# A change to a kernel

A Trainium2 kernel in raw Bass. Each change is traced through the code before it is run; then its result is given, and at the end why.

## The inputs

From the reference program:

~~~python
kernel_name = 'mk_conv_attn_hybrid_d4_conv_nchw1024_r4_e5d30c'
~~~

The reference program's inputs, by name, type and shape:

~~~text
x: float32 [8, 256, 16, 16]
L0_conv_theta_w: float32 [128, 256]
L0_conv_theta_b: float32 [128]
L0_conv_phi_w: float32 [128, 256]
L0_conv_phi_b: float32 [128]
L0_conv_g_w: float32 [128, 256]
L0_conv_g_b: float32 [128]
L0_conv_wz_w: float32 [256, 128]
L0_conv_wz_b: float32 [256]
L0_conv_bn_gamma: float32 [256]
L0_conv_bn_beta: float32 [256]
L1_conv_w1: float32 [64, 256, 1, 1]
L1_conv_peg_w: float32 [64, 1, 3, 3]
L1_conv_peg_b: float32 [64]
L1_conv_w2: float32 [64, 64, 3, 3]
L1_conv_w3: float32 [256, 64, 1, 1]
L1_conv_bn1_g: float32 [64]
L1_conv_bn1_b: float32 [64]
L1_conv_bn1_m: float32 [64]
L1_conv_bn1_v: float32 [64]
L1_conv_bn2_g: float32 [64]
L1_conv_bn2_b: float32 [64]
L1_conv_bn2_m: float32 [64]
L1_conv_bn2_v: float32 [64]
L1_conv_bn3_g: float32 [256]
L1_conv_bn3_b: float32 [256]
L1_conv_bn3_m: float32 [256]
L1_conv_bn3_v: float32 [256]
L2_attn_w_in: float32 [256, 768]
L2_attn_b_in: float32 [768]
L2_attn_w_out: float32 [256, 256]
L2_attn_b_out: float32 [256]
L2_ffn_weight: float32 [256, 256]
L3_attn_w_q: float32 [256, 256]
L3_attn_w_k: float32 [256, 256]
L3_attn_w_v: float32 [256, 256]
L3_attn_w_o: float32 [256, 256]
L3_ffn_We: float32 [8, 256, 256]
L3_ffn_be: float32 [8, 256]
L3_ffn_Wr: float32 [8, 256]
L3_ffn_br: float32 [8]
L3_ffn_Wo: float32 [256, 256]
L3_ffn_bo: float32 [256]
~~~

## The kernel

This version passes the check below. Parts that the changes do not touch are left out, as marked.

~~~python
from contextlib import ExitStack
import concourse.bass as bass
from concourse import mybir
F32 = mybir.dt.float32
BF16 = mybir.dt.bfloat16
I32 = mybir.dt.int32
ALU = mybir.AluOpType
ACT = mybir.ActivationFunctionType
AX = mybir.AxisListType
P = 128
BATCH, CH, IMG = 8, 256, 16
PIX = IMG * IMG
TOK = BATCH * PIX
NC2 = CH // P
INTER = 128
POOLED = PIX // 4
QUART = TOK // 4
WID = 64
PAD = IMG + 2
HEADS, DH = 16, 16
GROUPS = 4
EXPERTS = 8
SLOT = 32
QMAX = 2.0 ** 15 - 1.0
MIN_ABS = 1e-12
# ... lines 26 to 28 left out
EPS = 1e-5
MASKED = -1e30
QUARTERS = (2, 0, 3, 1)
def columns(*fields):
    at, out = 0, {}
    for name, width in fields:
        out[name] = (at, width)
        at += width
    return out, at
FIX, FIX_N = columns(("ident", P), ("ones", P), ("stack", P), ("tie", 2 * EXPERTS),
                     ("low_half", 1), ("half_sign", 1), ("half_shift", 1), ("minus_half", 2))
FIXB, FIXB_N = columns(("ident", P), ("tri0", 4 * P), ("tri1", 2 * P))
# ... lines 41 to 45 left out
QUANT = W1["peg_b"][0]
WT, WT_N = columns(("in0", NC2 * 3 * CH), ("out0", NC2 * CH), ("in1", NC2 * 3 * CH), ("out1", NC2 * CH),
                   ("tern", NC2 * CH), ("bv0", CH), ("bo0", CH), ("bq0", NC2), ("bk0", NC2))
WM, WM_N = columns(("We", NC2 * EXPERTS * CH), ("Wr", NC2 * EXPERTS), ("Wo", NC2 * CH), ("be", CH), ("bo", NC2),
                   ("br", 2 * EXPERTS))
UNITS = 3 * GROUPS
RING = 6
OUT_LEAD = 0
BODY = 12
PT_RING = 6
STACKS = 3
LAG = 6
PARTS_OF_MAX = 2
Q_PARTS = (0, 0, 1, 1, 0, 2)
K_PARTS = (0, 1, 0, 1, 2, 0)
STACK = DH * len(Q_PARTS)
MAX_ROWS = PARTS_OF_MAX * HEADS // GROUPS
MAX_AT, BIAS_AT = STACK, STACK + MAX_ROWS
BIAS_ROWS = 6
def attention():
    out = [("S", u, u) for u in range(UNITS)]
    out += [("MS", g, 3 * g + 2) for g in range(GROUPS)]
    out += [("M", g, 3 * g + 4) for g in range(GROUPS)]
    out += [("X", u, u + LAG) for u in range(UNITS)]
    out += [("O0", g, 3 * g + LAG + 3) for g in range(GROUPS)]
    out += [("O1", g, 3 * g + LAG + 4) for g in range(GROUPS)]
    out += [("OX", g, 3 * g + LAG + 6) for g in range(GROUPS)]
    return out
LONG = ("V", "PR", "FF", "E")
FLOW = {
    0: (("LNa", 0, 0, -21), ("LNb", 0, 0, -19), ("XB", 0, 0, -17), ("T", 0, 0, -18), ("Q", 0, 0, -16),
        ("SPLIT", 0, 0, -15), ("K", 0, 0, -15), ("SPLIT", 0, 1, -14), ("LOAD", 0, 0, -11), ("LOAD", 0, 1, -10),
        ("V", 0, 0, -10), ("PAD", 0, 0, -9), ("AT", 0, 0, 22), ("PR", 0, 0, 23), ("LNa", 1, 0, 24), ("LNb", 1, 0, 25),
        ("T", 1, 0, 27), ("FF", 1, 0, 29)),
    2: (("LNa", 2, 0, -21), ("LNb", 2, 0, -19), ("T", 2, 0, -18), ("Q", 2, 0, -16),
        ("SPLIT", 2, 0, -15), ("K", 2, 0, -15), ("SPLIT", 2, 1, -14), ("LOAD", 2, 0, -11), ("LOAD", 2, 1, -10),
        ("V", 2, 0, -10), ("AT", 2, 0, 22), ("PR", 2, 0, 23),
        ("LNa", 3, 0, 24), ("LNb", 3, 0, 25), ("T", 3, 0, 26), ("R", 3, 0, 27), ("RT", 3, 0, 27),
        ("RT", 3, 1, 28), ("RT", 3, 2, 29), ("RT", 3, 3, 30), ("GT", 3, 0, 31),
        ("GB", 3, 0, 32), ("E", 3, 0, 33), ("E", 3, 1, 34), ("E", 3, 2, 35), ("E", 3, 3, 36), ("E", 3, 4, 37),
        ("E", 3, 5, 39), ("E", 3, 6, 40), ("E", 3, 7, 41), ("CT", 3, 0, 43), ("FO", 3, 0, 45)),
}
BODIES = [(0, b) for b in range(BATCH)] + [(2, b) for b in range(BATCH)]
def body(stage, batch):
    return BODIES.index((stage - stage % 2, batch))
def in_order(engines):
    out = []
    for at, (s, b) in enumerate(BODIES):
        for k, (kind, n, step) in enumerate(attention()):
            group = 0 if engines == "tensor" or kind in ("S", "MS", "M") else 2
            out.append(((BODY * at + step, group, 0, -at, k), (kind, s, b, n)))
        for k, (kind, stage, n, step) in enumerate(FLOW[s]):
            place = (step, 1) if engines == "tensor" else (step + 1, 1) if kind in LONG else (step, 2)
            out.append(((BODY * at + place[0], place[1], 1, -at, k), (kind, stage, b, n)))
    return [piece for _, piece in sorted(out)]
JOBS = ("S", "M", "X", "OX", "T", "Q", "K", "V", "AT", "PR", "FF", "R", "GT", "GB", "E", "CT", "FO")
SETTLED = {"LNa": 2, "MS": 1, "OX": 1, "R": 1, "RT": 3, "E": 1}
def settled(piece):
    return SETTLED.get(piece[0], 0) + (piece[0] == "RT" and piece[3] == 3)
def signals(piece, bank):
    kind, n = piece[0], piece[3]
    out = []
    if kind in JOBS:
        out += [(f"bank_full{bank}", 1), (f"bank_drained{bank}", 1)]
    if kind == "O1":
        out += [(f"bank_full{6 + n % 2}", 1), (f"bank_drained{6 + n % 2}", 1)]
    if kind in SETTLED:
        out.append(("dve_step", settled(piece)))
    out += {"LNa": [("var_ready", 1), ("rstd_ready", 1)], "LNb": [("xn_ready", 1)], "XB": [("x_biased", 1)],
            "MS": [("max_split", 1)], "PAD": [("padded", 3)] if piece[2] < STACKS else [], "FO": [("out_stored", 16)],
            "Q": [("first_ready0", 1)], "K": [("first_ready1", 1)],
            "SPLIT": [(f"second_ready{n}", 1), (f"third_ready{n}", 1), (f"parts_stored{n}", 16)],
            "LOAD": [(f"stack_loaded{n}", 16 * (len(Q_PARTS) + (piece[1] == 0 and n == 0)))],
            "R": [("router_shifted", 1)], "RT": {0: [("router_exp", 1)], 3: [("gates_ready", 1)]}.get(n, [])}.get(kind, [])
    return out
class Counts:
    def __init__(self):
        self.bank, self.after, self.total = {}, {}, {}
        jobs = 0
        for p in in_order("tensor"):
            if p[0] in JOBS:
                self.bank[p] = jobs % RING
                jobs += 1
            self.add(p, [(name, k) for name, k in signals(p, self.bank.get(p)) if name.startswith("bank")])
        for p in in_order("others"):
            self.add(p, [(name, k) for name, k in signals(p, self.bank.get(p)) if not name.startswith("bank")])
    def add(self, piece, signalled):
        for name, k in signalled:
            self.total[name] = self.total.get(name, 0) + k
            self.after[piece, name] = self.total[name]
COUNTS = Counts()
def build(nc, x_in, fix_in, fixb_in, bias_in, w0_in, w1_in, wt_in, wm_in, parts_dram, out):
    ctx = ExitStack()
    with ctx:
        def sb(name, shape, dt=F32, c=ctx):
            return c.enter_context(nc.sbuf_tensor(name, shape, dt))
        def sem(name):
            return ctx.enter_context(nc.semaphore(name))
        ps = ctx.enter_context(nc.psum_tensor("ps", [P, 8, 512], F32))
# ... lines 145 to 148 left out
        X = sb("X", [P, 2 * BATCH, CH])
        def F(name, lo=0, n=None):
            at, w = FIX[name]
            return fix[:, at + lo:at + lo + (w - lo if n is None else n)]
        def FB(name, lo=0, n=None):
            at, w = FIXB[name]
            return fixb[:, at + lo:at + lo + (w - lo if n is None else n)]
        def T(name, lo=0, n=None):
            at, w = WT[name]
            return wt[:, at + lo:at + lo + (w - lo if n is None else n)]
        def M(name, lo=0, n=None):
            at, w = WM[name]
            return wm[:, at + lo:at + lo + (w - lo if n is None else n)]
        fix_loaded = sem("fix_loaded")
        fixb_loaded = sem("fixb_loaded")
# ... lines 164 to 171 left out
        with ExitStack() as c1:
            def eb(name, shape, dt=F32):
                return sb(name, shape, dt, c1)
# ... lines 175 to 213 left out
            def A0(name, lo_=0, n=None):
                a_, w_ = W0[name]
                return w0[:, a_ + lo_:a_ + lo_ + (w_ - lo_ if n is None else n)]
            def A1(name, lo_=0, n=None):
                a_, w_ = W1[name]
                return w1[:, a_ + lo_:a_ + lo_ + (w_ - lo_ if n is None else n)]
            cols = iter(range(112))
            def col(n=1):
                c = [next(cols) for _ in range(n)]
                return small[:, c[0]:c[0] + n]
# ... lines 224 to 309 left out
                def z_deviation(o):
                    pool.wait_ge(z_var, o + 1)
                    pool.tensor_tensor(z_rstd[:, o:o + 1], z_ve[:, o:o + 1], F("minus_half", 0, 1), ALU.pow)\
                        .then_inc(z_pow, 1)
                def add_x(o, n):
                    q = QUARTERS[n]
                    pool.wait_ge(z_scaled, 4 * o + n + 1)
                    x_ = x1[:, o, q * QUART:(q + 1) * QUART]
                    pool.tensor_tensor(x_, x_, xc[:, o, q * QUART:(q + 1) * QUART], ALU.add).then_inc(x1_by_pool, 1)
# ... lines 319 to 377 left out
                def all_max(k, ready):
                    pe.wait_ge(max_ready, ready)
                    pe.matmul(ps[:, 7, 0:P], gmax[k].broadcast_to([P, P]), F("ident"), start=True, stop=True)\
                      .then_inc(max_rows, 1)
# ... lines 382 to 440 left out
                def z_to_sbuf(o, q):
                    act.wait_ge(z_done, 4 * o + q + 1)
                    act.activation(z[:, o, q * QUART:(q + 1) * QUART], ps[:, (6 + 4 * o + q) % 8, :], ACT.Identity,
                                   bias=A0("wz_b", o, 1)).then_inc(z_out, 1)
                def scale_z(o, n):
                    sl = slice(QUARTERS[n] * QUART, (QUARTERS[n] + 1) * QUART)
                    act.wait_ge(z_affine, o + 1)
                    act.activation(x1[:, o, sl], z[:, o, sl], ACT.Identity, scale=z_a[:, o:o + 1],
                                   bias=z_b[:, o:o + 1]).then_inc(z_scaled, 1)
# ... lines 450 to 489 left out
            def _(dve):
                steps = [0]
                def settle(ins):
                    steps[0] += 1
                    ins.then_inc(dve_done, 1)
                    dve.wait_ge(dve_done, steps[0])
# ... lines 496 to 519 left out
                def quantised(name, dst):
                    a_, n_ = W1[name]
                    m_, s_ = qbits[:, a_:a_ + n_], qsign[:, a_:a_ + n_]
                    return dve.tensor_tensor(dst, m_, s_, ALU.mult)
# ... lines 524 to 538 left out
                    op = dve.tensor_scalar(dwq[:, tap, :], F("stack"), pegq[:, tap:tap + 1], None, ALU.mult)
# ... lines 540 to 567 left out
                def stats_of(o, quarters):
                    for q in quarters:
                        dve.wait_ge(z_out, 4 * o + q + 1)
                        op = dve.bn_stats(zst[:, o, q, :], z[:, o, q * QUART:(q + 1) * QUART])
                    return op
                def variance(o):
                    settle(dve.bn_aggr(zmv[:, o, :], zst[:, o].rearrange("p a n -> p (a n)")))
                    dve.tensor_scalar(z_ve[:, o:o + 1], zmv[:, o, 1:2], EPS, None, ALU.add).then_inc(z_var, 1)
                def affine_z(o):
                    c = slice(o, o + 1)
                    dve.wait_ge(z_pow, o + 1)
                    settle(dve.tensor_tensor(z_a[:, c], z_rstd[:, c], A0("gamma", o, 1), ALU.mult))
                    settle(dve.tensor_tensor(z_t[:, c], z_a[:, c], zmv[:, o, 0:1], ALU.mult))
                    dve.tensor_tensor(z_b[:, c], A0("beta", o, 1), z_t[:, c], ALU.subtract).then_inc(z_affine, 1)
                def add_x(o, n):
                    q = QUARTERS[n]
                    dve.wait_ge(z_scaled, 4 * o + n + 1)
                    x_ = x1[:, o, q * QUART:(q + 1) * QUART]
                    settle(dve.tensor_tensor(x_, x_, xc[:, o, q * QUART:(q + 1) * QUART], ALU.add))
                def max_x(o, n):
                    q = QUARTERS[n]
                    if n % 2 == 0:
                        dve.wait_ge(x1_by_pool, 2 * o + n // 2 + 1)
                    return dve.tensor_reduce(maxes[0][:, 4 * o + n:4 * o + n + 1], x1[:, o, q * QUART:(q + 1) * QUART],
                                             AX.X, ALU.max, apply_absolute_value=True)
# ... lines 593 to 609 left out
                def scale_of(k, n, acc_scale=None):
                    dve.wait_ge(max_rows, k + 1)
                    settle(dve.tensor_reduce(top[k], ps[:, 7, 0:P], AX.X, ALU.max))
                    if acc_scale is not None:
                        settle(dve.tensor_tensor(scl[k], top[k], acc_scale, ALU.mult))
                        settle(dve.tensor_scalar(scl[k], scl[k], MIN_ABS, 1.0 / QMAX, ALU.max, ALU.mult))
                    else:
                        settle(dve.tensor_scalar(scl[k], top[k], MIN_ABS, 1.0 / QMAX, ALU.max, ALU.mult))
                    settle(dve.reciprocal(isc[k], scl[k]))
                    if acc_scale is not None:
                        settle(dve.tensor_tensor(fac[k], isc[k], acc_scale, ALU.mult))
                    dve.tensor_tensor(facn[k], fac[k], F("low_half"), ALU.mult).then_inc(scale_ready, 1)
                def affine_of(k):
                    if k == 3:
                        settle(dve.tensor_scalar(aff_a[2], inv_g[2], scl[k], None, ALU.mult))
                    else:
                        settle(dve.tensor_tensor(aff_a[k - 1], inv_g[k - 1], scl[k], ALU.mult))
# ... lines 627 to 667 left out
                for q in range(4):
                    sl = slice(q * QUART, (q + 1) * QUART)
                    for o in range(NC2):
                        n = 2 * q + o
                        dve.wait_ge(conv_done, 12 + n + 1)
                        dve.scalar_tensor_tensor(pre[:, o, sl], ps[:, (4 + n) % 8, :], aff_a[2][:, o:o + 1], x1[:, o, sl],
                                                 ALU.mult, ALU.add).then_inc(res_added, 1)
                for n in range(1, 8, 2):
                    dve.wait_ge(tok_done, n + 1)
                    dve.tensor_copy(X[:, 2 * n:2 * n + 2, :].rearrange("p a n -> p (a n)"), ps[:, (4 + n) % 8, :])\
                       .then_inc(tok_out_dve, 1)
        with ExitStack() as c2:
            def lb(name, shape, dt=F32):
                return sb(name, shape, dt, c2)
            xn = lb("xn", [P, 2, 2, CH])
# ... lines 683 to 693 left out
            QS = lb("QS", [P, STACKS, HEADS, PIX], BF16)
            KS = lb("KS", [P, STACKS, HEADS, PIX], BF16)
            V = lb("V", [P, STACKS, 2, HEADS, SLOT])
            nmax = lb("nmax", [P, 2, GROUPS, 2, 4])
            nparts = lb("nparts", [P, 2, 2, PARTS_OF_MAX, 4], BF16)
            PT = lb("PT", [P, PT_RING, 512])
            OT = lb("OT", [P, 2, PIX])
            oinv = lb("oinv", [P, 2, 2, 4])
            attn = lb("attn", [P, 2, CH])
            attnT = lb("attnT", [P, NC2, PIX])
            lg = lb("lg", [P, 6, 2, EXPERTS])
            l1 = lb("l1", [P, 3, 2])
            gate = lb("gate", [P, 2, EXPERTS])
            gateT = lb("gateT", [EXPERTS, 2, P])
            acc = lb("acc", [P, 2, CH])
            accT = lb("accT", [P, NC2, PIX])
            res = lb("res", [P, 2, NC2, PIX])
            sems = {name: sem(name) for name in COUNTS.total}
            prepared = sem("prepared")
            bias_loaded = sem("bias_loaded")
            asked = {}
            def wait(eng, name, piece, less=0):
                value = COUNTS.after.get((piece, name)) if piece else None
                if value is not None and value - less > asked.get((id(eng), name), 0):
                    asked[id(eng), name] = value - less
                    eng.wait_ge(sems[name], value - less)
            def bank_number(piece):
                if piece is None:
                    return None
                return 6 + piece[3] % 2 if piece[0] == "O1" else COUNTS.bank.get(piece)
            def full(eng, piece):
                wait(eng, f"bank_full{bank_number(piece)}", piece)
            def drained(eng, piece, less=0):
                wait(eng, f"bank_drained{bank_number(piece)}", piece, less)
            def bank(piece):
                return ps[:, COUNTS.bank[piece], :]
            def drain(piece):
                return sems[f"bank_drained{COUNTS.bank[piece]}"]
            def flat(ap):
                return ap.rearrange("p a n -> p (a n)")
            def which(stage):
                return stage % 2
            def normT(stage, batch):
                return xnT3[:, batch % 2] if stage == 3 else xnT[:, which(stage)]
            def before(piece, by=1):
                return piece[0], piece[1], piece[2] - by, piece[3]
            def previous(kind, stage, batch, n, by=1):
                at = body(stage, batch) - by
                if at < 0:
                    return None
                s, b = BODIES[at]
                return kind, s + stage % 2, b, n
            def stack(stage, batch):
                return body(stage, batch) % STACKS
            def earlier_unit(kind, stage, batch, n, by, per):
                return previous(kind, stage, batch, (n - by) % per, (by - n + per - 1) // per)
            def rows_of(stage):
                return slice(0, BIAS_AT + (BIAS_ROWS if stage == 0 else 0))
            def sync_piece(sp, piece):
                kind, stage, batch, n = piece
                if kind == "SPLIT":
                    wait(sp, f"stack_loaded{n}", previous("LOAD", stage, batch, n))
                    wait(sp, f"third_ready{n}", piece)
                    sp.dma_start(parts_dram[n].rearrange("r (c p) n -> p (r c) n", p=P),
                                 parts[:, n].rearrange("p r c n -> p (r c) n"))\
                        .then_inc(sems[f"parts_stored{n}"], 16)
                if kind == "LOAD":
                    full(sp, previous("X", stage, batch, UNITS - 1, STACKS))
                    wait(sp, f"parts_stored{n}", ("SPLIT", stage, batch, n))
                    for c, r in enumerate((Q_PARTS, K_PARTS)[n]):
                        sp.dma_start((QS, KS)[n][DH * c:DH * (c + 1), stack(stage, batch)],
                                     parts_dram[n, r].rearrange("(h d) n -> d h n", d=DH))\
                            .then_inc(sems[f"stack_loaded{n}"], 16)
                    if stage == 0 and n == 0:
                        zeros = fixb_in[P - 1:P, FIXB["tri0"][0]:FIXB["tri0"][0] + 4 * P].bitcast(BF16)
                        sp.dma_start(QS[MAX_AT:MAX_AT + MAX_ROWS, stack(stage, batch)].rearrange("p (a h) n -> p a (h n)", h=2),
                                     zeros.unsqueeze(1).broadcast_to([MAX_ROWS, HEADS // 2, 4 * P]))\
                            .then_inc(sems[f"stack_loaded{n}"], 16)
                if kind == "FO":
                    wait(sp, "out_stored", before(piece))
                    drained(sp, piece)
                    sp.dma_start(out[OUT_LEAD + batch:OUT_LEAD + batch + 1, :, :].rearrange("b (c p) n -> p (b c) n", p=P),
                                 res[:, batch % 2]).then_inc(sems["out_stored"], 16)
            def pool_piece(pool, piece):
                kind, stage, batch, n = piece
                if kind == "LNa":
                    wait(pool, "var_ready", piece)
                    pool.tensor_tensor(rstd[:, which(stage)], ve[:, which(stage)], F("minus_half"), ALU.pow)\
                        .then_inc(sems["rstd_ready"], 1)
                if kind == "XB":
                    wait(pool, "xn_ready", ("LNb", stage, batch, 0))
                    x_ = X[:, 2 * batch:2 * batch + 2, :]
                    pool.tensor_tensor(x_, x_, T("bo0").unsqueeze(1).broadcast_to([P, 2, CH]), ALU.add)\
                        .then_inc(sems["x_biased"], 1)
                if kind == "PAD" and batch < STACKS:
                    pads = V[:, stack(stage, batch)].rearrange("p t h s -> p (t h) s")
                    done = COUNTS.after[piece, "padded"]
                    pool.memset(pads[:, :, DH + 1:], 0.0).then_inc(sems["padded"], 1)
                    pool.memset(pads[:, :, DH:DH + 1], 1.0).then_inc(sems["padded"], 1)
                    pool.wait_ge(sems["padded"], done - 1)
                    if batch == 0:
                        pool.wait_ge(fixb_loaded, 16)
                    chosen = FB("ident")[MAX_AT:MAX_AT + MAX_ROWS, MAX_AT:MAX_AT + MAX_ROWS]
                    half = MAX_ROWS // PARTS_OF_MAX
                    one_per_row = [chosen[:, r * half:(r + 1) * half].unsqueeze(1).unsqueeze(3)
                                   .broadcast_to([MAX_ROWS, GROUPS, half, PIX]) for r in range(PARTS_OF_MAX)]
                    pool.tensor_tensor(KS[MAX_AT:MAX_AT + MAX_ROWS, stack(stage, batch)]
                                       .rearrange("p (g h) n -> p g h n", h=half), *one_per_row, ALU.add)\
                        .then_inc(sems["padded"], 1)
                    pool.wait_ge(sems["padded"], done)
                if kind == "SPLIT" and (stage, batch) != (0, 0):
                    split(pool, piece)
            def split(eng, piece):
                kind, stage, batch, n = piece
                drained(eng, ("QK"[n], stage, batch, 0))
                second, third = (parts[:, n, r] for r in (1, 2))
                by_row = "p c (m n) -> p (c m) n"
                wait(eng, f"parts_stored{n}", previous(*piece))
                if (stage, batch) == (0, 0):
                    eng.tensor_copy(second, rest[:, n]).then_inc(sems[f"second_ready{n}"], 1)
                else:
                    eng.tensor_tensor(second.rearrange(by_row, n=P), rest[:, n].rearrange(by_row, n=P),
                                      F("ones").unsqueeze(1).broadcast_to([P, NC2 * 2, P]), ALU.mult)\
                       .then_inc(sems[f"second_ready{n}"], 1)
                wait(eng, f"second_ready{n}", piece)
                eng.tensor_tensor(third, rest[:, n], second, ALU.subtract).then_inc(sems[f"third_ready{n}"], 1)
            def tensor_piece(pe, piece):
                kind, stage, batch, n = piece
# ... lines 822 to 826 left out
                def turn4(src):
                    for c in range(NC2):
                        for t in range(2):
                            mm = pe.transpose(d[:, c * PIX + t * P:c * PIX + (t + 1) * P],
                                              src[:, t, c * P:(c + 1) * P], F("ident"))
                    return mm
                def rows(w, w_at, src):
                    for o in range(NC2):
                        for c in range(NC2):
                            mm = pe.matmul(d[:, o * PIX:(o + 1) * PIX],
                                           w[:, c * 3 * CH + w_at + o * P:c * 3 * CH + w_at + (o + 1) * P],
                                           src[:, c, :], start=(c == 0), stop=(c == 1))
                    return mm
                def toks(w, wstep, w_at, src, width=CH):
                    for t in range(2):
                        for c in range(NC2):
                            mm = pe.matmul(d[:, t * width:(t + 1) * width], src[:, c, t * P:(t + 1) * P],
                                           w[:, c * wstep + w_at:c * wstep + w_at + width],
                                           start=(c == 0), stop=(c == 1))
                    return mm
                if kind == "T":
                    wait(pe, "xn_ready", ("LNb", stage, batch, 0))
                    mm = turn4(xn[:, which(stage)])
                if kind in ("Q", "K", "V"):
# ... lines 851 to 857 left out
                        mm = rows(w, 0 if kind == "Q" else CH, normT(stage, batch))
                if kind == "S":
                    if n == 0:
                        if piece == ("S", *BODIES[0], 0):
                            pe.wait_ge(fixb_loaded, 16)
                            pe.wait_ge(bias_loaded, 32 * STACKS)
                        wait(pe, "padded", ("PAD", stage, batch, 0))
                        for k in range(2):
                            wait(pe, f"stack_loaded{k}", ("LOAD", stage, batch, k))
                    g, part = n // 3, n % 3
                    r = rows_of(0) if stage == 0 else slice(0, STACK)
                    if part == 0:
                        pe.matmul(d, FB("ident"), FB("tri0"), start=True, stop=False, skip_group_check=True)
# ... lines 871 to 881 left out
                if kind == "M":
                    wait(pe, "max_split", ("MS", *piece[1:]))
                    for t in range(2):
                        mm = pe.matmul(d[MAX_AT:MAX_AT + MAX_ROWS, t * P:(t + 1) * P],
# ... lines 886 to 913 left out
                if kind == "O1":
                    o = ps[:, 6 + n % 2, :]
                    drained(pe, ("X", stage, batch, 3 * n + 2))
                    for j in range(4):
                        mm = pe.matmul(o[32 * j:32 * j + 32, P:PIX], V[:, at, 1, 4 * n + j, :],
                                       PT[:, (3 * n + 2) % PT_RING, j * P:(j + 1) * P],
                                       start=False, stop=True, skip_group_check=True)
                    mm.then_inc(sems[f"bank_full{6 + n % 2}"], 1)
                if kind == "OX":
                    drained(pe, ("O1", stage, batch, n))
# ... lines 924 to 936 left out
                        mm = toks(T("tern"), CH, 0, normT(stage, batch))
                    else:
                        mm = toks(M("Wr"), EXPERTS, 0, normT(stage, batch), EXPERTS)
                if kind == "GT":
                    wait(pe, "gates_ready", ("RT", stage, batch, 3))
                    for t in range(2):
                        mm = pe.transpose(d[0:EXPERTS, t * P:(t + 1) * P], gate[:, t, :], F("ident"))
                if kind == "GB":
                    drained(pe, ("GT", stage, batch, 0))
                    for t in range(2):
                        mm = pe.matmul(d[:, t * CH:(t + 1) * CH], gateT[:, t, :], M("be")[0:EXPERTS, :],
                                       start=True, stop=True)
                if kind == "E":
# ... lines 950 to 966 left out
                if kind in JOBS:
                    mm.then_inc(sems[f"bank_full{COUNTS.bank[piece]}"], 1)
            def scalar_piece(act, piece):
                kind, stage, batch, n = piece
                par = batch % 2
                def copy_out(dst):
                    act.activation(dst, bank(piece), ACT.Copy).then_inc(drain(piece), 1)
                if kind == "T":
                    full(act, piece)
                    full(act, {3: ("E", 3, batch - 2, 7), 1: ("FF", 1, batch - 1, 0)}.get(stage, ("V", stage, batch - 1, 0)))
                    copy_out(flat(normT(stage, batch)))
                if kind in ("Q", "K"):
                    k = "QK".index(kind)
                    full(act, piece)
                    wait(act, f"parts_stored{k}", previous("SPLIT", stage, batch, k))
                    if stage == 0:
                        bias = bq_scaled if kind == "Q" else T("bk0")
                        for c in range(NC2):
                            op = act.activation(parts[:, k, 0, c, :], bank(piece)[:, c * PIX:(c + 1) * PIX], ACT.Identity,
                                                bias=bias[:, c:c + 1])
                    else:
                        op = act.activation(flat(parts[:, k, 0]), bank(piece), ACT.Copy)
                    op.then_inc(sems[f"first_ready{k}"], 1)
                if kind == "M":
                    full(act, piece)
                    act.activation(QS[MAX_AT:MAX_AT + MAX_ROWS, stack(stage, batch), 4 * n:4 * n + 4, :],
                                   bank(piece)[MAX_AT:MAX_AT + MAX_ROWS, 0:PIX].unsqueeze(1)
                                   .broadcast_to([MAX_ROWS, 4, PIX]), ACT.Copy).then_inc(drain(piece), 1)
                if kind == "X":
                    full(act, piece)
                    pt_free(act, piece)
                    act.activation(PT[:, n % PT_RING, :], bank(piece), ACT.Exp).then_inc(drain(piece), 1)
                if kind == "O1":
                    full(act, piece)
                    full(act, earlier_unit("OX", stage, batch, n, 2, GROUPS))
                    act.activation(OT[:, n % 2, :], ps[:, 6 + n % 2, 0:PIX], ACT.Copy)\
                        .then_inc(sems[f"bank_drained{6 + n % 2}"], 1)
                if kind == "AT":
                    full(act, piece)
                    full(act, ("PR", stage, batch - 1, 0))
                    copy_out(flat(attnT))
                if kind == "RT" and n == 0:
                    wait(act, "router_shifted", ("R", stage, batch, 0))
                    act.activation(lg[:, 5], lg[:, 1], ACT.Exp).then_inc(sems["router_exp"], 1)
                if kind == "GT":
                    full(act, piece)
                    act.activation(flat(gateT), bank(piece)[0:EXPERTS, 0:2 * P], ACT.Copy).then_inc(drain(piece), 1)
                if kind == "GB":
                    full(act, piece)
# ... lines 1016 to 1028 left out
            def pt_free(eng, piece):
                earlier = earlier_unit("X", *piece[1:], PT_RING, UNITS)
                if earlier:
                    full(eng, ("O1", *earlier[1:3], earlier[3] // 3))
            def vector_piece(dve, piece):
# ... lines 1034 to 1036 left out
                def settle(ins):
                    local[0] += 1
                    ins.then_inc(sems["dve_step"], 1)
                    wait(dve, "dve_step", piece, settled(piece) - local[0])
                def rows_of_x():
                    return xt[:, par] if stage == 3 else X[:, 2 * batch:2 * batch + 2, :]
                if kind in ("LNa", "LNb"):
                    m, src = which(stage), rows_of_x()
                if kind == "LNa":
# ... lines 1046 to 1054 left out
                    settle(op)
                    dve.tensor_tensor(ve[:, m], ve[:, m], mv[:, m, :, 1], ALU.add).then_inc(sems["var_ready"], 1)
                if kind == "LNb":
                    wait(dve, "rstd_ready", ("LNa", stage, batch, 0))
                    full(dve, ("T", stage, batch - 1, 0))
                    for t in range(2):
                        op = dve.tensor_scalar(xn[:, m, t, :], src[:, t, :], mv[:, m, t, 0:1], rstd[:, m, t:t + 1],
                                               ALU.subtract, ALU.mult)
                    op.then_inc(sems["xn_ready"], 1)
                if kind in ("Q", "K"):
                    k = "QK".index(kind)
                    wait(dve, f"first_ready{k}", piece)
                    wait(dve, f"third_ready{k}", previous("SPLIT", stage, batch, k))
                    if stage == 0:
                        bias = bq_scaled if kind == "Q" else T("bk0")
                        for c in range(NC2):
                            op = dve.scalar_tensor_tensor(rest[:, k, c, :], bank(piece)[:, c * PIX:(c + 1) * PIX],
                                                          bias[:, c:c + 1], parts[:, k, 0, c, :], ALU.add, ALU.subtract)
                    else:
                        op = dve.tensor_tensor(flat(rest[:, k]), bank(piece), flat(parts[:, k, 0]), ALU.subtract)
                    op.then_inc(drain(piece), 1)
                if kind == "SPLIT" and (stage, batch) == (0, 0):
                    split(dve, piece)
                if kind == "V":
                    full(dve, piece)
                    full(dve, previous("O1", stage, batch, GROUPS - 1, STACKS))
                    for t in range(2):
                        dst = V[:, stack(stage, batch), t, :, 0:DH]
                        src = bank(piece)[:, t * CH:(t + 1) * CH].rearrange("p (h d) -> p h d", d=DH)
                        if stage == 0:
# ... lines 1085 to 1096 left out
                if kind == "MS":
# ... lines 1098 to 1101 left out
                    settle(dve.tensor_copy(first, nmax[:, par, n]))
                    dve.tensor_tensor(second, nmax[:, par, n], first, ALU.subtract).then_inc(sems["max_split"], 1)
                if kind == "OX":
                    full(dve, piece)
# ... lines 1106 to 1122 left out
                m, su = l1[:, 1, :], l1[:, 2, :]
                def wide(v):
                    return v.unsqueeze(2).broadcast_to([P, 2, EXPERTS])
                def first_largest(D, one):
                    settle(dve.scalar_tensor_tensor(C, D, 0.0, F("tie").rearrange("p (t e) -> p t e", t=2),
                                                    ALU.is_equal, ALU.mult))
                    settle(dve.tensor_reduce(m, C, AX.X, ALU.max))
                    settle(dve.tensor_tensor(one, C, wide(m), ALU.is_equal))
                if kind == "R":
                    full(dve, piece)
                    dve.tensor_tensor(L, bank(piece)[:, 0:2 * EXPERTS].rearrange("p (t e) -> p t e", t=2),
                                      M("br").rearrange("p (t e) -> p t e", t=2), ALU.add).then_inc(drain(piece), 1)
                    drained(dve, piece)
                    settle(dve.tensor_reduce(l1[:, 0, :], L, AX.X, ALU.max))
                    dve.tensor_tensor(D, L, wide(l1[:, 0, :]), ALU.subtract).then_inc(sems["router_shifted"], 1)
                if kind == "RT" and n == 0:
                    wait(dve, "router_shifted", ("R", stage, batch, 0))
                    first_largest(D, one)
                if kind == "RT" and n == 1:
# ... lines 1142 to 1146 left out
                if kind == "RT" and n == 3:
                    wait(dve, "router_exp", ("RT", stage, batch, 0))
                    settle(dve.tensor_tensor(one, one, two, ALU.add))
                    settle(dve.tensor_reduce(su, E, AX.X, ALU.add))
                    settle(dve.reciprocal(m, su))
                    settle(dve.tensor_tensor(one, one, E, ALU.mult))
                    dve.tensor_tensor(gate[:], one, wide(m), ALU.mult).then_inc(sems["gates_ready"], 1)
                if kind == "E":
                    t, e = n // 4, n % 4
                    if e == 0:
                        drained(dve, ("GB", stage, batch, 0))
                    else:
                        drained(dve, ("E", stage, batch, n - 1))
                    full(dve, piece)
                    for k in range(2):
                        op = dve.scalar_tensor_tensor(acc[:, t, :], bank(piece)[:, k * CH:(k + 1) * CH],
                                                      gate[:, t, 2 * e + k:2 * e + k + 1], acc[:, t, :], ALU.mult, ALU.add)
                        if k == 0:
                            settle(op)
                    op.then_inc(drain(piece), 1)
                assert local[0] == settled(piece), piece
            with nc.Block() as block:
                @block.sync
                def _(sp):
                    for k, stacks in enumerate((QS, KS)):
                        for par in range(STACKS):
                            sp.dma_start(stacks[BIAS_AT:BIAS_AT + BIAS_ROWS, par], bias_in[:, k].bitcast(BF16))\
                              .then_inc(bias_loaded, 16)
                    for piece in in_order("others"):
                        sync_piece(sp, piece)
                    sp.wait_ge(sems["out_stored"], COUNTS.total["out_stored"])
                @block.gpsimd
                def _(pool):
                    for piece in in_order("others"):
                        pool_piece(pool, piece)
                @block.tensor
                def _(pe):
                    for piece in in_order("tensor"):
                        tensor_piece(pe, piece)
                @block.scalar
                def _(act):
                    act.wait_ge(prepared, 1)
                    for piece in in_order("others"):
                        scalar_piece(act, piece)
                @block.vector
                def _(dve):
                    dve.wait_ge(wt_loaded, 16)
                    dve.tensor_scalar(bq_scaled[:], T("bq0"), DH ** -0.5, None, ALU.mult).then_inc(prepared, 1)
                    for piece in in_order("others"):
                        vector_piece(dve, piece)
def bf16_bits(np, v):
    u = np.ascontiguousarray(v, np.float32).view(np.uint32)
    return ((u + 0x7FFF + (u >> 16 & 1)) >> 16).astype(np.uint16)
def _fixed(np):
    fix = np.zeros((P, FIX_N), np.float32)
    def put(name, v):
        a, n = FIX[name]
        fix[:, a:a + n] = v
# ... lines 1205 to 1209 left out
    put("tie", np.tile(EXPERTS - np.arange(EXPERTS), 2)[None, :])
# ... lines 1211 to 1215 left out
    def putb(name, v):
        a, n = FIXB[name]
        fb[:v.shape[0], a:a + n] = v
    tri = np.where(r[None, :] <= r[:, None], 0.0, MASKED)
    putb("ident", np.eye(P))
    putb("tri0", np.tile(tri, (1, 4)))
    putb("tri1", np.tile(tri, (1, 2)))
    def parts(v):
        out, v = [], np.asarray(v, np.float32)
        for _ in range(3):
            h = (bf16_bits(np, v).astype(np.uint32) << 16).view(np.float32)
            out.append(h)
            v = v - h
        return np.stack(out)
# ... lines 1230 to 1237 left out
def kernel(**inputs):
# ... lines 1239 to 1244 left out
    def chunks(w):
        return w.reshape(-1, P, w.shape[1]).transpose(1, 0, 2).reshape(P, -1)
    def cols(vec):
        return vec.reshape(-1, P).T
    def twice(a):
        return np.concatenate([a, a], 0)
    def pack(layout, total, **parts):
        buf = np.zeros((P, total), f32)
        for name, a in parts.items():
            at, n = layout[name]
            buf[:, at:at + n] = a
        return buf
# ... lines 1257 to 1279 left out
    wm = pack(WM, WM_N, We=chunks(v["L3_ffn_We"].transpose(2, 0, 1).reshape(CH, EXPERTS * CH)),
              Wr=chunks(v["L3_ffn_Wr"].T), Wo=chunks(v["L3_ffn_Wo"].T), be=be, bo=cols(v["L3_ffn_bo"]),
              br=np.tile(v["L3_ffn_br"], 2)[None, :])
# ... lines 1283 to 1287 left out
    args = [nc.dram_tensor(n, a.shape, _mybir.dt.from_np(a.dtype), kind="ExternalInput").ap() for n, a in arrays.items()]
    parts_dram = nc.dram_tensor("parts_dram", (2, 3, CH, PIX), _mybir.dt.bfloat16, kind="Internal").ap()
    out = nc.dram_tensor("out_dram", (OUT_LEAD + BATCH, CH, PIX), _mybir.dt.float32, kind="ExternalOutput").ap()
# ... lines 1291 to 1294 left out
~~~

## The check

Each version is built for the chip and then run in the instruction-level simulator with its race detector on. The run must end, and the outputs must be finite and agree with the reference within bounds. A version can fail by a data race, a semaphore race, a deadlock, NaN or inf, wrong values, a read of memory that it has not written, or a refusal by the build. The simulator fills memory that was never written with NaN and refuses most reads of bytes that still belong to an earlier tile.

## Change 1, to the kernel above

~~~diff
--- before.py
+++ after.py
@@ -74,17 +74,18 @@
 LONG = ("V", "PR", "FF", "E")
 FLOW = {
     0: (("LNa", 0, 0, -21), ("LNb", 0, 0, -19), ("XB", 0, 0, -17), ("T", 0, 0, -18), ("Q", 0, 0, -16),
-        ("SPLIT", 0, 0, -15), ("K", 0, 0, -15), ("SPLIT", 0, 1, -14), ("LOAD", 0, 0, -11), ("LOAD", 0, 1, -10),
-        ("V", 0, 0, -10), ("PAD", 0, 0, -9), ("AT", 0, 0, 22), ("PR", 0, 0, 23), ("LNa", 1, 0, 24), ("LNb", 1, 0, 25),
+        ("SPLIT", 0, 0, -15), ("K", 0, 0, -15), ("SPLIT", 0, 1, -14), ("V", 0, 0, -14), ("LOAD", 0, 0, -12),
+        ("LOAD", 0, 1, -11), ("AT", 0, 0, 22), ("PR", 0, 0, 23), ("LNa", 1, 0, 24), ("LNb", 1, 0, 25),
         ("T", 1, 0, 27), ("FF", 1, 0, 29)),
     2: (("LNa", 2, 0, -21), ("LNb", 2, 0, -19), ("T", 2, 0, -18), ("Q", 2, 0, -16),
-        ("SPLIT", 2, 0, -15), ("K", 2, 0, -15), ("SPLIT", 2, 1, -14), ("LOAD", 2, 0, -11), ("LOAD", 2, 1, -10),
-        ("V", 2, 0, -10), ("AT", 2, 0, 22), ("PR", 2, 0, 23),
+        ("SPLIT", 2, 0, -15), ("K", 2, 0, -15), ("SPLIT", 2, 1, -14), ("V", 2, 0, -14), ("LOAD", 2, 0, -12),
+        ("LOAD", 2, 1, -11), ("AT", 2, 0, 22), ("PR", 2, 0, 23),
         ("LNa", 3, 0, 24), ("LNb", 3, 0, 25), ("T", 3, 0, 26), ("R", 3, 0, 27), ("RT", 3, 0, 27),
         ("RT", 3, 1, 28), ("RT", 3, 2, 29), ("RT", 3, 3, 30), ("GT", 3, 0, 31),
-        ("GB", 3, 0, 32), ("E", 3, 0, 33), ("E", 3, 1, 34), ("E", 3, 2, 35), ("E", 3, 3, 36), ("E", 3, 4, 37),
-        ("E", 3, 5, 39), ("E", 3, 6, 40), ("E", 3, 7, 41), ("CT", 3, 0, 43), ("FO", 3, 0, 45)),
+        ("GB", 3, 0, 32), ("E", 3, 0, 35), ("E", 3, 1, 36), ("E", 3, 2, 37), ("E", 3, 3, 38), ("E", 3, 4, 39),
+        ("E", 3, 5, 40), ("E", 3, 6, 41), ("E", 3, 7, 42), ("CT", 3, 0, 44), ("FO", 3, 0, 45)),
 }
+AHEAD = {1: 6, 2: 12}
 BODIES = [(0, b) for b in range(BATCH)] + [(2, b) for b in range(BATCH)]
 def body(stage, batch):
     return BODIES.index((stage - stage % 2, batch))
@@ -94,7 +95,9 @@
         for k, (kind, n, step) in enumerate(attention()):
             group = 0 if engines == "tensor" or kind in ("S", "MS", "M") else 2
             out.append(((BODY * at + step, group, 0, -at, k), (kind, s, b, n)))
-        for k, (kind, stage, n, step) in enumerate(FLOW[s]):
+        for k, (kind, stage, n, step) in enumerate(FLOW[s] + ((("PAD", 0, 0, -13),) if at == 0 else ())):
+            if step < 0:
+                step -= AHEAD.get(at, 0)
             place = (step, 1) if engines == "tensor" else (step + 1, 1) if kind in LONG else (step, 2)
             out.append(((BODY * at + place[0], place[1], 1, -at, k), (kind, stage, b, n)))
     return [piece for _, piece in sorted(out)]
@@ -112,7 +115,7 @@
     if kind in SETTLED:
         out.append(("dve_step", settled(piece)))
     out += {"LNa": [("var_ready", 1), ("rstd_ready", 1)], "LNb": [("xn_ready", 1)], "XB": [("x_biased", 1)],
-            "MS": [("max_split", 1)], "PAD": [("padded", 3)] if piece[2] < STACKS else [], "FO": [("out_stored", 16)],
+            "MS": [("max_split", 1)], "PAD": [("padded", 3), ("chosen", 1), ("chosen_spread", 16 * (STACKS - 1))], "FO": [("out_stored", 16)],
             "Q": [("first_ready0", 1)], "K": [("first_ready1", 1)],
             "SPLIT": [(f"second_ready{n}", 1), (f"third_ready{n}", 1), (f"parts_stored{n}", 16)],
             "LOAD": [(f"stack_loaded{n}", 16 * (len(Q_PARTS) + (piece[1] == 0 and n == 0)))],
@@ -698,6 +701,7 @@
             nparts = lb("nparts", [P, 2, 2, PARTS_OF_MAX, 4], BF16)
             PT = lb("PT", [P, PT_RING, 512])
             OT = lb("OT", [P, 2, PIX])
+            chosen = lb("chosen", [P, HEADS // GROUPS], BF16)
             oinv = lb("oinv", [P, 2, 2, 4])
             attn = lb("attn", [P, 2, CH])
             attnT = lb("attnT", [P, NC2, PIX])
@@ -769,6 +773,11 @@
                         sp.dma_start(QS[MAX_AT:MAX_AT + MAX_ROWS, stack(stage, batch)].rearrange("p (a h) n -> p a (h n)", h=2),
                                      zeros.unsqueeze(1).broadcast_to([MAX_ROWS, HEADS // 2, 4 * P]))\
                             .then_inc(sems[f"stack_loaded{n}"], 16)
+                if kind == "PAD":
+                    wait(sp, "chosen", piece)
+                    for k in range(1, STACKS):
+                        sp.dma_start(KS[MAX_AT:MAX_AT + MAX_ROWS, k], KS[MAX_AT:MAX_AT + MAX_ROWS, 0])\
+                            .then_inc(sems["chosen_spread"], 16)
                 if kind == "FO":
                     wait(sp, "out_stored", before(piece))
                     drained(sp, piece)
@@ -785,22 +794,6 @@
                     x_ = X[:, 2 * batch:2 * batch + 2, :]
                     pool.tensor_tensor(x_, x_, T("bo0").unsqueeze(1).broadcast_to([P, 2, CH]), ALU.add)\
                         .then_inc(sems["x_biased"], 1)
-                if kind == "PAD" and batch < STACKS:
-                    pads = V[:, stack(stage, batch)].rearrange("p t h s -> p (t h) s")
-                    done = COUNTS.after[piece, "padded"]
-                    pool.memset(pads[:, :, DH + 1:], 0.0).then_inc(sems["padded"], 1)
-                    pool.memset(pads[:, :, DH:DH + 1], 1.0).then_inc(sems["padded"], 1)
-                    pool.wait_ge(sems["padded"], done - 1)
-                    if batch == 0:
-                        pool.wait_ge(fixb_loaded, 16)
-                    chosen = FB("ident")[MAX_AT:MAX_AT + MAX_ROWS, MAX_AT:MAX_AT + MAX_ROWS]
-                    half = MAX_ROWS // PARTS_OF_MAX
-                    one_per_row = [chosen[:, r * half:(r + 1) * half].unsqueeze(1).unsqueeze(3)
-                                   .broadcast_to([MAX_ROWS, GROUPS, half, PIX]) for r in range(PARTS_OF_MAX)]
-                    pool.tensor_tensor(KS[MAX_AT:MAX_AT + MAX_ROWS, stack(stage, batch)]
-                                       .rearrange("p (g h) n -> p g h n", h=half), *one_per_row, ALU.add)\
-                        .then_inc(sems["padded"], 1)
-                    pool.wait_ge(sems["padded"], done)
                 if kind == "SPLIT" and (stage, batch) != (0, 0):
                     split(pool, piece)
             def split(eng, piece):
@@ -861,7 +854,11 @@
                         if piece == ("S", *BODIES[0], 0):
                             pe.wait_ge(fixb_loaded, 16)
                             pe.wait_ge(bias_loaded, 32 * STACKS)
-                        wait(pe, "padded", ("PAD", stage, batch, 0))
+                        first_body = ("PAD", *BODIES[0], 0)
+                        wait(pe, "padded", first_body)
+                        wait(pe, "chosen", first_body)
+                        if stack(stage, batch):
+                            wait(pe, "chosen_spread", first_body)
                         for k in range(2):
                             wait(pe, f"stack_loaded{k}", ("LOAD", stage, batch, k))
                     g, part = n // 3, n % 3
@@ -987,6 +984,12 @@
                     else:
                         op = act.activation(flat(parts[:, k, 0]), bank(piece), ACT.Copy)
                     op.then_inc(sems[f"first_ready{k}"], 1)
+                if kind == "PAD":
+                    wait(act, "padded", piece)
+                    one_per_row = chosen[MAX_AT:MAX_AT + MAX_ROWS, :].unsqueeze(1).unsqueeze(3)
+                    act.activation(KS[MAX_AT:MAX_AT + MAX_ROWS, 0].rearrange("p (g h) n -> p g h n", g=GROUPS),
+                                   one_per_row.broadcast_to([MAX_ROWS, GROUPS, HEADS // GROUPS, PIX]), ACT.Copy)\
+                       .then_inc(sems["chosen"], 1)
                 if kind == "M":
                     full(act, piece)
                     act.activation(QS[MAX_AT:MAX_AT + MAX_ROWS, stack(stage, batch), 4 * n:4 * n + 4, :],
@@ -1075,6 +1078,15 @@
                     op.then_inc(drain(piece), 1)
                 if kind == "SPLIT" and (stage, batch) == (0, 0):
                     split(dve, piece)
+                if kind == "PAD":
+                    pads = V[:].rearrange("p a t h s -> p (a t h) s")
+                    dve.memset(pads[:, :, DH + 1:], 0.0).then_inc(sems["padded"], 1)
+                    dve.memset(pads[:, :, DH:DH + 1], 1.0).then_inc(sems["padded"], 1)
+                    dve.wait_ge(fixb_loaded, 16)
+                    rows = slice(MAX_AT, MAX_AT + MAX_ROWS)
+                    half = MAX_ROWS // PARTS_OF_MAX
+                    dve.tensor_tensor(chosen[rows, :], FB("ident", MAX_AT, half)[rows, :],
+                                      FB("ident", MAX_AT + half, half)[rows, :], ALU.add).then_inc(sems["padded"], 1)
                 if kind == "V":
                     full(dve, piece)
                     full(dve, previous("O1", stage, batch, GROUPS - 1, STACKS))
@@ -1153,6 +1165,7 @@
                     dve.tensor_tensor(gate[:], one, wide(m), ALU.mult).then_inc(sems["gates_ready"], 1)
                 if kind == "E":
                     t, e = n // 4, n % 4
+                    wait(dve, "gates_ready", ("RT", stage, batch, 3))
                     if e == 0:
                         drained(dve, ("GB", stage, batch, 0))
                     else:
~~~

### Trace

1. The diff in order.
- `FLOW`: both flows move V from -10 to -14 and LOAD from -11/-10 to -12/-11. PAD leaves flow 0. In flow 2, E0..E7 move from 33,34,35,36,37,39,40,41 to 35..42, and CT from 43 to 44. FO stays at 45.
- `AHEAD` and `in_order`: negative steps of bodies 1 and 2 come 6 and 12 earlier. PAD exists once, at -13 of body 0.
- `signals`: PAD gives padded 3, chosen 1, chosen_spread 32.
- New SBUF tensor `chosen` [P,4] bf16, 8 bytes per partition.
- SP: PAD waits for chosen, then makes two DMAs from KS slot 0, rows 96:104, to slots 1 and 2.
- Pool: the PAD block goes.
- PE, S at n == 0: waits for padded, chosen and, where the stack is not 0, chosen_spread.
- ACT: PAD writes KS rows 96:104 of slot 0.
- DVE: PAD does two memsets on V and one add into `chosen`. E gets a wait on gates_ready.

2. PAD values. STACK = 96, so MAX_AT = 96, MAX_ROWS = 8, half = 4. `FB("ident", MAX_AT, half)[rows, :]` holds a one at rows 96..99 and the second slice at rows 100..103, so chosen[96+i, j] = 1 where i % 4 == j. ACT broadcasts it to [8,4,4,256] over (g h). The removed block added the same two slices with the same broadcast. Both DVE inputs start at partition 96, one quadrant, and both are SBUF. The ACT operands are SBUF as well. Legal.

3. PAD counts. DVE increments padded three times. ACT waits for 3 before it reads `chosen`, and PE waits for 3 before any S, hence before V is read. ACT increments chosen once; SP and PE wait for 1. The two DMAs bring chosen_spread to 32, and only the full 32 is waited for. The removed Pool waits protected only Pool's own writes. V's data write touches `0:DH` and the memsets touch `DH:`, so they are disjoint. LOAD writes KS rows 0:96, the bias DMA rows 104:110. Closed.

4. Can PAD hang? The SP stream stops at (-13,2) for ACT, which waits for DVE. Before that point ACT and DVE need body 0's Q, K and SPLIT, whose SP store is at (-14,2), and body 1's LNa at 12-21-6 = -15. None needs SP's LOAD at -12. The chain ends at `dve.wait_ge(fixb_loaded, 16)`; that load is on an unseen line, and PE waits for the same value.

5. `AHEAD` by hand. Body 1: LNb -13, T -12, Q -10, SPLIT0 -9, V -8, LOAD -6/-5. Body 2: LNb -7, T -6, Q -4, V -2, LOAD 0/1. Does xnT get overwritten early? ACT's T waits for full of V of the batch before: PE has V(0) at -14 before T(1) at -12, and V(1) at -8 before T(2) at -6. Does parts_dram? SPLIT(1) at -9 waits for stack_loaded of LOAD(0) at -12/-11. No cycle.

6. Stack reuse. Body 3 has V on PE at 22 and on DVE at 23, into slot 0. DVE waits `full(dve, previous("O1", ..., GROUPS - 1, STACKS))`; O1(body 0, 3) is at 9+10 = 19 on PE. LOAD at 24 waits for X(body 0, 11) at 17. Both waited for, both earlier.

7. Bank ring. Modulo 12, V shares step 10 with S, M, X and AT. After V on PE come AT, S11, X11, PR, S12, then X12, which reuses V's bank. DVE drains V at (11,1), needing nothing later than S11. No cycle. PE's bank wait itself is left out.

8. CT against the next GB. CT(b) is at 44 and GB(b+1) at 32+12 = 44. The key has -at, so GB(b+1) now goes ahead of CT(b) on PE and on ACT. If ACT's GB waits for CT(b), PE still reaches CT: its bank predecessor is X of step 43, drained earlier, and E7(b) is drained at 43. The ACT lines for `acc` are left out, so nothing is concluded on that wait.

9. Does `gate` survive until the last E? It is `lb("gate", [P, 2, EXPERTS])`, indexed `gate[:, t, ...]`, so the 2 is the token half and there is one copy for all batches. The writer is RT n == 3, `dve.tensor_tensor(gate[:], ...)`, at step 30, place (30,2). The reader is E, in `LONG`, on DVE at (step+1, 1).
- Before the change: E7(b) at 12at + 42, group 1; RT3(b+1) at 12at + 12 + 30 = 12at + 42, group 2. The read came just ahead of the write.
- After it: E7(b) at 12at + 43, group 1; RT3(b+1) still at 12at + 42, group 2. The write comes first.
- Numbers for body 8 (stage 2, batch 0): RT3 of batch 1 at 108+30 = 138, E7 of batch 0 at 96+43 = 139. E6(0), at (138,1), is still ahead of the write. This repeats for batches 0..6.

10. Does a wait hold E7 to its own gates or order it after the write? The added `wait(dve, "gates_ready", ("RT", stage, batch, 3))` asks for batch b's count, already asked at E0, so it emits nothing at E7 and says nothing about b+1. `drained(E6)` concerns an op before RT3(b+1). `full(E7)` comes from PE at 12at + 42, while PE first waits for the gates of b+1 at GT(b+1), 12at + 43, which is later. Between the write and E7, DVE has only S of step 139, group 0; S is not in `SETTLED`, so `assert local[0] == settled(piece)` leaves it no settle, and PE's S at 139 precedes GT(b+1). E7's `settle(op)` comes after its k == 0 op has read gate.

11. So `gate[:] = ...` of batch b+1 and the read `gate[:, t, 2 * e + k:...]` of E7(b) are a write and a later read on DVE with no semaphore between them. The Trainium skill's VectorE page states that the drain does not make a same-engine read after write safe, and this kernel settles its dependent DVE pairs for that reason. Even if the read lands after the write, it multiplies batch 0's experts 6 and 7 by batch 1's gates, so the values are wrong too.

12. Remaining places. E0 at 35 is after GB at 32 and its drain. xnT3 of parity b is rewritten at 26+24 = 50, after E7 on PE at 42. FO at 45 follows CT at 44. `chosen` adds 8 bytes.

13. Ranking. The one certain fault is the overwrite of `gate` ahead of E7. It is fixed in program order from batch 0 to batch 1 of stage 3. Two symptoms compete: the unordered write and read, met during the run by the race detector, and wrong outputs, seen only at the final comparison. The race should be met first; wrong values would be the result if the detector took DVE's queue order as enough. The forecast is a data race on `gate`.

Verdict before the run: it fails with a data race (chance of passing: 4 in 100).

### Result

The version failed with a data race.

~~~text
RaceCondition: Single-core race (core 0)
READ(gate) without proper synchronization with prior op WRITE(gate) which is DVE instruction #827, but this READ is only synchronized with DVE instructions through #826.
Prior Instruction I-7603 : DVE TensorTensor wait:S[dve_step]>=172 out=[dt.float32@gate_set:[[16, 128], [1, 16]]] in=[dt.float32@lg_set+48:[[96, 128], [1, 16]], dt.float32@l1_set+2:[[6, 128], [1, 2], [0, 8]]] op=AluOpType.mult  update:S[gates_ready]++1
Current Instruction I-7608 : DVE TensorScalarPtr wait:S[bank_full0]>=78 out=[dt.float32@acc_set+256:[[512, 128], [1, 256]]] in=[dt.float32@ps_set:[[4096, 128], [1, 256]], dt.float32@gate_set+14:[[16, 128], [1, 1]], dt.float32@acc_set+256:[[512, 128], [1, 256]]] op0=AluOpType.mult reverse0=False op1=AluOpType.add reverse1=False apply_transpose=False is_tensor_scalar_addr=False is_scalar_tensor_tensor=True is_tensor_tensor_scan=False negate_second_output=False  update:S[dve_step]++1
~~~

## Trying a fix

Steps 9 to 11 found it: I-7603 is RT n == 3 of batch b+1 writing `gate`, and I-7608 is E7 of batch b, k == 0, since 14 = 8 + 2 * 3. Moving RT3 to 31 restores read before write without another `gate` copy.

~~~diff
--- before.py
+++ after.py
@@ -82,5 +82,5 @@
         ("LOAD", 2, 1, -11), ("AT", 2, 0, 22), ("PR", 2, 0, 23),
         ("LNa", 3, 0, 24), ("LNb", 3, 0, 25), ("T", 3, 0, 26), ("R", 3, 0, 27), ("RT", 3, 0, 27),
-        ("RT", 3, 1, 28), ("RT", 3, 2, 29), ("RT", 3, 3, 30), ("GT", 3, 0, 31),
+        ("RT", 3, 1, 28), ("RT", 3, 2, 29), ("RT", 3, 3, 31), ("GT", 3, 0, 31),
         ("GB", 3, 0, 32), ("E", 3, 0, 35), ("E", 3, 1, 36), ("E", 3, 2, 37), ("E", 3, 3, 38), ("E", 3, 4, 39),
         ("E", 3, 5, 40), ("E", 3, 6, 41), ("E", 3, 7, 42), ("CT", 3, 0, 44), ("FO", 3, 0, 45)),
~~~

RT3(b+1) now stands at 12at + 43, group 2, behind E7(b) in group 1, as in the passing kernel. On DVE it crosses only E7. GT on PE waits for gates_ready; E7's matmuls precede that GT, so no cycle forms. Counts are recomputed and space is unchanged. The risk is a hidden fault where GB(b+1) now precedes CT(b), since the lines guarding `acc` are left out. It probably passes. Chance of passing: 84 in 100.

The patched version passed the check.

The run confirms that the reordering clears the race and that no hidden fault stops the check; the patched version was not run on a chip. The patch cures the fault, since E7 again reads its own batch's gates before RT3(b+1) overwrites them. It gives up RT3's step of lead over GT and keeps every step that the change set. The try's "On DVE it crosses only E7" is too narrow: RT3 also moves behind S of that step, where there is one, as step 10 lists it. The DVE lines for S are left out. It leaves `gate` with one copy: DVE's program order puts RT3(b+1) behind E7(b), and RT3's settles ahead of its write to `gate` cover E7's reads.

## Why change 1 failed

The rule is the race message's: a read must be synchronized with the newest write queued before it. Before the change, DVE's program order kept the next batch's write behind E7.

A chip would be harmed (not run): the failing code queues batch b+1's write ahead of batch b's read, so a landed write gives wrong gates, and the Trainium skill's VectorE page says the drain does not make such a read safe either.

The trace in hindsight. The forecast before the first run was right. Steps 9 to 11 decided it, with the very pair of the message. Step 3 is false in "protected only Pool's own writes": `pool.wait_ge(fixb_loaded, 16)` guarded Pool's read of the loaded `ident`; DVE now has that wait. Step 7 is false as a general count in "then X12, which reuses V's bank": for body 12, V at 130 is followed by AT, S, X, PR, E0 (96 + 35 = 131) and S, so S reuses the bank; V is drained before it, without harm. Step 4's list is incomplete: V(0), at (-13,1), and LNb(1), at (-13,2) with the larger body number, also precede PAD on DVE; their printed waits do not name LOAD. Step 8 is false as a general statement in "its bank predecessor is X of step 43": that holds for batches 0 to 2 of stage 3, where the Q of five bodies later stands before GB. For batch 3 there is no such Q, and the predecessor is M of the same step, without harm. Step 8 left CT against GB open; the patched version keeps the steps of both, so its pass settles that for the check. Step 10's DVE work for S rests on left-out lines; the message settles only that no wait before E7's read covered #827. The wrong values named in step 11 share this cause and are gone in the patched version.

To carry over. When a schedule table moves a consumer later, recompute the engine's sort keys for the last reader and for the next writer of the same copy of every buffer that the consumer reads. A wait on the reader's own batch count does not protect it from the next batch's write.
